# A change to a kernel

A Trainium2 kernel in Tile. Each change is traced through the code before it is run; then its result is given, and at the end why.

## The kernel

This version passes the check below. Parts that the changes do not touch are left out, as marked.

~~~python
from contextlib import ExitStack
import concourse.bass as bass
import concourse.tile as tile
from concourse import mybir
from concourse._compat import with_exitstack
F32 = mybir.dt.float32
BF16 = mybir.dt.bfloat16
AF = mybir.ActivationFunctionType
ALU = mybir.AluOpType
ENGINES = (
    mybir.EngineType.PE, mybir.EngineType.DVE, mybir.EngineType.Activation,
    mybir.EngineType.Pool, mybir.EngineType.SP,
)
P = 128
NB, H, W, DM = 8, 48, 48, 96
L = H * W
DIN = 192
NS = 16
NLAYER = 4
# ... lines 20 to 26 left out
EDGE = 4 * W
QUAD = 4
ROWS = 10
CHUNKS = [(r * W, min(ROWS, H - r) * W) for r in range(0, H, ROWS)]
NCH = len(CHUNKS)
BANK = 512
SCAN = 16 * W
SCANS = [(s, min(SCAN, L - s)) for s in range(0, L, SCAN)]
EROWS = 3
ECHUNKS = [(r * W, min(EROWS, H - r) * W) for r in range(0, H, EROWS)]
C_CONVW, C_CONVB, C_DTB, C_ALOG, C_D, C_G, C_B = 0, 9, 10, 14, 78, 82, 83
# ... lines 38 to 41 left out
    o, at = {}, 0
# ... lines 43 to 53 left out
def ss2d_layers_kernel(ctx: ExitStack, tc: tile.TileContext, x_in, consts, weights, out):
    nc = tc.nc
    cpool = ctx.enter_context(tc.tile_pool(name="const", bufs=1))
    wpool = ctx.enter_context(tc.tile_pool(name="w", bufs=2))
    dpool = ctx.enter_context(tc.tile_pool(name="diag", bufs=1))
    upool = ctx.enter_context(tc.tile_pool(name="u", bufs=4))
    ddpool = ctx.enter_context(tc.tile_pool(name="dd", bufs=2))
    ypool = ctx.enter_context(tc.tile_pool(name="y", bufs=1))
    rpool = ctx.enter_context(tc.tile_pool(name="brow", bufs=2))
    cbpool = ctx.enter_context(tc.tile_pool(name="cb", bufs=9))
# ... lines 64 to 69 stand in the diff
    dram = ctx.enter_context(tc.tile_pool(name="dram", bufs=2, space=bass.MemoryType.DRAM))
    pacc = ctx.enter_context(tc.tile_pool(name="pacc", bufs=1, space=bass.MemoryType.PSUM))
    pb = ctx.enter_context(tc.tile_pool(name="pb", bufs=2, space=bass.MemoryType.PSUM))
    psum = ctx.enter_context(tc.tile_pool(name="psum", bufs=2, space=bass.MemoryType.PSUM))
# ... lines 74 to 76 left out
    ident = cst[:, 0:P]
    mean_w = cst[:, P : 2 * P]
    group_w = cst[0:DM, 2 * P : 2 * P + DM]
# ... lines 80 to 83 left out
    ln_eps = cpool.tile([P, 1], F32, name="ln_eps")
# ... lines 85 to 90 left out
    PARTS = 3
# ... lines 92 to 95 left out
    for b in range(2):
# ... lines 97 to 102 left out
        nc.vector.tensor_copy(
            pick2[:, :, 64 * b : 64 * b + 64],
            sel[: 2 * NR, b, :].unsqueeze(2).to_broadcast([2 * NR, NS, 64]),
        )
    nc.vector.tensor_copy(pick, sel[:NR, 0, :])
    mine = cpool.tile([P, 2], F32, name="mine")
# ... lines 109 to 117 stand in the diff
            self.rank = r = RANKS[l]
            self.nx = nx(r)
            cols, n = weight_columns(r)
            wt = wpool.tile([P, n], F32, name=f"w_{l}", tag="w")
            nc.sync.dma_start(wt, weights[l])
            part = {k: wt[:, a:b] for k, (a, b) in cols.items()}
            self.inw = part["inw"][0:DM]
            self.xp = part["xp"].rearrange("p (t f m) -> p t f m", t=2, f=2)
            self.dtw = part["dtw"].rearrange("p (k d) -> p k d", k=4)
            self.outw = part["outw"].rearrange("p (t c) -> p t c", t=2)
            self.par = part["par"].rearrange("p (t c) -> p t c", t=2)
            self.diag = None
        def derive(self):
# ... lines 131 to 144 stand in the diff
                mybir.AxisListType.X, ALU.max,
            )
            self.dsum = wpool.tile([P, 2], F32, name=f"dsum_{l}", tag="dsum")
# ... lines 148 to 158 stand in the diff
        def column(self, t, c):
            return self.par[:, int(t == 2), c : c + 1]
    layers = {}
    xs = {}
    state = {}
# ... lines 164 to 167 left out
    def silu(o, i, **kw):
        with tc.issue_after(nc.scalar.activation(o, i, AF.Silu, **kw).ins):
            nc.scalar.preload_act_table_set("natural_log_exp_and_others")
    def bank():
        return psum.tile([P, BANK], F32, name="ps", tag="ps")
# ... lines 173 to 183 stand in the diff
        def padded(name):
            pad = tmp.tile([P, H + 2, W + 2], F32, name=name, tag="tmp")
            nc.gpsimd.memset(pad[:, 0 : H + 2 : H + 1, :], 0.0)
            nc.gpsimd.memset(pad[:, 1 : H + 1, 0 : W + 2 : W + 1], 0.0)
# ... lines 188 to 194 stand in the diff
                ps = bank()
                for j in range(9):
                    dy, dx = divmod(j, 3)
                    nc.tensor.matmul(
                        ps[:, :m],
                        ly.diag[:, int(t == 2), j, :],
                        pad[:, r0 + dy : r0 + dy + nr, dx : dx + W],
# ... lines 202 to 242 stand in the diff
            yield from ly.derive()
        pad2 = padded(f"pad2_{l}_{p}")
# ... lines 245 to 266 stand in the diff
                nc.sync.dma_start(x, src[b])
            for _ in range(4):
                yield
            st = sm1.tile([DM, NCH, 6], F32, name="st", tag="st")
            for i, (c0, m) in enumerate(CHUNKS):
                nc.vector.bn_stats(st[:, i, :], x[:, c0 : c0 + m])
                if i % 2 == 1:
                    yield
            mv = sm1.tile([DM, 2], F32, name="mv", tag="mv")
# ... lines 276 to 298 stand in the diff
            q0 = 64 * b
            for c0, m in CHUNKS:
                r0, nr = c0 // W, m // W
                rows = slice(1 + r0, 1 + r0 + nr)
                ps = bank()
# ... lines 304 to 310 stand in the diff
                ps = bank()
# ... lines 312 to 318 stand in the diff
                )
# ... lines 320 to 379 stand in the diff
        c.dts = sm2.tile([64, SCAN], F32, name="dts", tag="dts")
        for b in c.batches:
            q0 = 32 * b if c.t == 2 else 0
# ... lines 383 to 386 left out
    def prepare(c):
        l, p, t, ph, d = c.l, c.p, c.t, c.ph, c.d
        ly, s = layers[l], state[l, p]
# ... lines 390 to 443 left out
    def pieces(m):
        return [(z, min(BANK, m - z)) for z in range(0, m, BANK)]
    def columns_of(l, t, ph, d, n):
        k = ph + 2 * d
        return layers[l].a[:, int(t == 2), k * NS + n : k * NS + n + 1]
    def picked(t, n):
# ... lines 450 to 459 stand in the diff
    class Chunk:
        def __init__(self, l, p, t, ph, d, i, group):
            self.l, self.p, self.t, self.ph, self.d, self.group = l, p, t, ph, d, group
            self.c0, self.m = SCANS[i if d == 0 else len(SCANS) - 1 - i]
            self.first, self.last = i == 0, i == len(SCANS) - 1
            self.batches = range(2) if t == 2 else (t,)
            self.brow = self.acc = self.dts = None
            self.cb, self.da, self.rq, self.b = {}, {}, {}, {}
# ... lines 468 to 495 left out
        def load(self, n):
            s, m, at = state[self.l, self.p], self.m, slice(self.c0, self.c0 + self.m)
            if n == 0:
                self.brow = rpool.tile([2 * NR, SCAN], BF16, name="brow", tag="brow")
# ... lines 500 to 506 stand in the diff
            for b in self.batches:
                o = cb[64 * b : 64 * b + 64] if self.t == 2 else cb
                rows = s["xd"][self.ph, b, row : row + 1, at]
                nc.sync.dma_start(
                    o[:, :m], rows.to_broadcast([64 if self.t == 2 else P, m])
                )
# ... lines 513 to 534 left out
        def scan(self, n):
            m = self.m
            way = (lambda z: z) if self.d == 0 else (lambda z: z[:, ::-1])
            carries = self.group["carry"]
            start = 0.0 if self.first else carries[:, n : n + 1]
            da, c = self.da.pop(n), self.cb[n][:, :m]
# ... lines 541 to 547 stand in the diff
            else:
                h = self.rq.pop(n)
                nc.vector.tensor_mul(b, h, b)
                nc.vector.tensor_tensor_scan(
                    way(h), ones.to_broadcast([P, m]), way(b), start, ALU.mult, ALU.add
                )
                nc.gpsimd.tensor_mul(c, c, da)
            nc.gpsimd.tensor_mul(c, c, h)
# ... lines 556 to 595 stand in the diff
            self.c0, self.m = 0 if d == 0 else L - EDGE, EDGE
            self.at = slice(self.c0, self.c0 + EDGE)
            self.first, self.last = ph == d == 0, ph == d == 1
            self.batches = range(2) if t == 2 else (t,)
            self.brow = self.acc = self.dts = None
            self.cb, self.da, self.rq, self.b = {}, {}, {}, {}
# ... lines 602 to 618 left out
        def load(self, i):
            s = state[self.l, self.p]
            if i == 0:
                self.brow = rpool.tile([2 * NR, SCAN], BF16, name="brow", tag="brow")
# ... lines 623 to 629 stand in the diff
            self.cb[i] = cb = self.quad(cb)
            for b in self.batches:
                o = cb[64 * b : 64 * b + 64] if self.t == 2 else cb
                rows = s["xd"][self.ph, b, row : row + QUAD, self.at]
                nc.sync.dma_start(
                    o, rows.unsqueeze(0).to_broadcast([64 if self.t == 2 else P, QUAD, EDGE])
                )
        def decay(self, i):
            self.da[i] = da = self.quad(apool.tile([P, SCAN], F32, name="da", tag="da"))
            for j in range(QUAD):
                nc.scalar.activation(
                    da[:, j, :], self.dl, AF.Exp,
                    scale=columns_of(self.l, self.t, self.ph, self.d, QUAD * i + j),
                )
        def spread(self, i):
# ... lines 645 to 648 left out
            self.b[i] = b = self.quad(b, 2 * BANK // QUAD)
            for j in range(QUAD):
                k, w = picked(self.t, QUAD * i + j)
                nc.tensor.matmul(b[:, j, :], w, self.brow[:k, :EDGE], start=True, stop=True)
        def scan(self, i):
# ... lines 654 to 660 stand in the diff
                    way(h[:, j, :]), ones.to_broadcast([P, EDGE]), way(b[:, j, :]), 0.0,
                    ALU.mult, ALU.add,
                )
            nc.gpsimd.tensor_mul(c, c, self.da.pop(i))
            nc.gpsimd.tensor_mul(c, c, h)
        def add_up(self, i):
            if i == 0:
                self.acc = pacc.tile([P, 2 * BANK], F32, name="acc", tag="acc")
            c = self.cb.pop(i)
            for j in range(QUAD):
                nc.tensor.matmul(
                    self.acc[:, :EDGE], ident, c[:, j, :],
# ... lines 673 to 679 stand in the diff
                s["y", t] = ypool.tile([P, L], F32, name=f"y_{l}_{p}_{t}", tag="y")
                nc.scalar.activation(
                    s["y", t], s["u"][t], AF.Copy,
                    scale=layers[l].dsum[:, int(t == 2) : int(t == 2) + 1],
                )
            y, acc = s["y", t], self.acc[:, :EDGE]
            if self.ph == 0:
                v = y[:, self.at]
            else:
                w0 = self.at.start // H
                v = y.rearrange("p (h w) -> p w h", w=W)[:, w0 : w0 + EDGE // H, :]
                acc = acc.rearrange("p (w h) -> p w h", h=H)
            nc.vector.tensor_add(v, v, acc)
            if self.last:
                if t == 0:
                    s["yd"] = dram.tile([3, P, L], F32, name=f"yd_{l}_{p}", tag="yd")
                nc.sync.dma_start(s["yd"][t], y)
    def epilogue(l, p):
        ly, s = layers[l], state[l, p]
        gn, yd, src = s["gn"], s["yd"], x_store(l, p)
        dst = x_store(l + 1, p) if l + 1 < NLAYER else None
# ... lines 701 to 715 stand in the diff
        def load(i):
            at = slice(ECHUNKS[i][0], sum(ECHUNKS[i]))
            x = sm2.tile([DM, 2, EM], F32, name="ex", tag="ex")
            nc.sync.dma_start(x, src[:, :, at].rearrange("b c m -> c b m"))
            y = sm2.tile([P, 3, EM], F32, name="ey", tag="ey")
            nc.sync.dma_start(y, yd[:, :, at].rearrange("t p m -> p t m"))
            loaded[i] = x, y
        load(0)
        for _ in range(3):
            yield
        for i, (c0, m) in enumerate(ECHUNKS):
# ... lines 727 to 755 stand in the diff
                nc.scalar.activation(
                    yc[:, ts, :], yc[:, ts, :], AF.Identity,
                    bias=ly.column(t, C_B), scale=ly.column(t, C_G),
# ... lines 759 to 764 left out
            for b in range(2):
                nc.tensor.matmul(
                    ps[half(b), 2, :], ly.inw[:, DIN + P : 2 * DIN], xn[:, b, :],
                    start=True, stop=True,
# ... lines 769 to 812 stand in the diff
    def keep_order(a, b):
        last = {}
        info = mybir.DependencyInfo(mybir.DependencyClass.NoSync, mybir.DependencyReason.DATA)
        for i in tc._region_blocks()[0].instructions[a:b]:
            if i.engine in ENGINES:
                if i.engine in last:
                    tc.add_manual_dep(i, last[i.engine], info, reason="order")
                last[i.engine] = i.name
    groups = [(t, ph, d) for t in range(3) for ph in range(2) for d in range(2)]
    LAG = 4
    LOADS, DECAYS = 3, 2
    def run(pairs, short):
# ... lines 825 to 837 left out
        def begin(l, p):
            if l not in layers:
                layers[l] = Layer(l)
            return prologue(l, p, l in short)
        todo = list(units())
        def get_ready(k):
# ... lines 844 to 850 left out
            if k < len(todo):
                (l, p, _), c, n = todo[k]
                if n == 0 and c.first and l not in short:
                    c.group["carry"] = capool.tile([P, NS], F32, name="carry", tag="carry")
                c.spread(n)
            early(DECAYS, "weigh")
            for i in range(k + DECAYS if k else 1, min(k + DECAYS + 1, len(todo))):
                todo[i][1].decay(todo[i][2])
# ... lines 859 to 865 stand in the diff
        for k, ((l, p, unit), c, n) in enumerate(todo):
            at = pairs.index((l, p))
            following = pairs[at + 1] if at + 1 < len(pairs) else None
            if l in short and unit == 0:
                mark()
            per = NS // QUAD if l in short else NS
# ... lines 872 to 885 stand in the diff
                drain(coming)
            if n == 10 and coming_to + 1 < len(chunks):
# ... lines 888 to 893 stand in the diff
            if k >= LAG:
                (bl, bp, _), b, bn = todo[k - LAG]
                b.add_up(bn)
# ... lines 897 to 909 stand in the diff
    keep_order(*marks[:2])
    every = sm1.tile([P, 1], F32, name="every", tag="every")
    nc.vector.tensor_reduce(every, faded, mybir.AxisListType.X, ALU.min)
    ps = bank()
# ... lines 914 to 916 left out
    with tc.If(nc.values_load(again, min_val=0, max_val=1) > 0):
# ... lines 918 to 931 left out
    inw, cw, cb, xp, dtw, dtb, alog, ds, g, b, outw = (
        np.asarray(inputs[pre + n], dtype=np.float32) for n in names
    )
    r = RANKS[l]
    if l == 3:
        inw, outw = inw.T, outw.T
        xp = np.stack([xp.T] * 4)
# ... lines 939 to 946 left out
        for ph in range(2)
    ]
    par = np.concatenate(
        [
            cw.reshape(DIN, 9),
            cb.reshape(DIN, 1),
            dtb.T,
            alog.transpose(1, 0, 2).reshape(DIN, 4 * NS),
# ... lines 955 to 960 left out
    cols, n = weight_columns(r)
# ... lines 962 to 985 left out
    args = {
        n: nc.dram_tensor(n, a.shape, mybir.dt.from_np(a.dtype), kind="ExternalInput").ap()
        for n, a in arrays.items()
    }
# ... lines 990 to 997 left out
~~~

## The check

Each version is built for the chip and then run in the instruction-level simulator with its race detector on. The run must end, and the outputs must be finite and agree with the reference within bounds. A version can fail by a data race, a semaphore race, a deadlock, NaN or inf, wrong values, a read of memory that it has not written, or a refusal by the build. The simulator fills memory that was never written with NaN and refuses most reads of bytes that still belong to an earlier tile. Tile gives a tile its slot at its first write; tiles of one tag take their slots in the order in which the code first writes them, while other ready work may be reordered; a deadlock over slots is found when the kernel is built.

## Change 1, to the kernel above

~~~diff
--- before.py
+++ after.py
@@ -64,6 +64,7 @@
     bbpool = ctx.enter_context(tc.tile_pool(name="bb", bufs=3))
     apool = ctx.enter_context(tc.tile_pool(name="da", bufs=5))
     capool = ctx.enter_context(tc.tile_pool(name="carry", bufs=2))
+    gnpool = ctx.enter_context(tc.tile_pool(name="gn", bufs=3))
     tmp = ctx.enter_context(tc.tile_pool(name="tmp", bufs=3))
     sm1 = ctx.enter_context(tc.tile_pool(name="sm1", bufs=1))
     sm2 = ctx.enter_context(tc.tile_pool(name="sm2", bufs=2))
@@ -109,9 +110,19 @@
     nc.vector.tensor_reduce(
         mine, ident.rearrange("p (b q) -> p b q", b=2), mybir.AxisListType.X, ALU.add
     )
-    mean_2 = cpool.tile([P, 2, P], F32, name="mean_2")
+    off = cpool.tile([P, P], F32, name="off")
+    nc.scalar.activation(off, mean_w, AF.Copy, scale=-1.0)
+    off_2 = cpool.tile([P, 2, P], F32, name="off_2")
+    off_22 = cpool.tile([P, P], F32, name="off_22")
     for b in range(2):
-        nc.vector.tensor_scalar_mul(mean_2[:, b, :], mean_w, mine[:, b : b + 1])
+        nc.scalar.activation(off_2[:, b, :], off, AF.Copy, scale=mine[:, b : b + 1])
+        nc.scalar.copy(off_22[:, 64 * b : 64 * b + 64], off_2[:, b, 0:64])
+    centre = cpool.tile([P, P], F32, name="centre")
+    nc.vector.tensor_add(centre, ident, off)
+    centre_22 = cpool.tile([P, P], F32, name="centre_22")
+    nc.vector.tensor_add(centre_22, ident, off_22)
+    minus_group = cpool.tile([DM, DM], F32, name="minus_group")
+    nc.scalar.activation(minus_group, group_w, AF.Copy, scale=-1.0)
     class Layer:
         def __init__(self, l):
             self.l = l
@@ -131,14 +142,14 @@
             l = self.l
             self.outw_2 = wpool.tile([P, 2, DM], F32, name=f"outw2_{l}", tag="outw2")
             for b in range(2):
-                nc.vector.tensor_scalar_mul(
-                    self.outw_2[:, b, :], self.outw[:, 1, :], mine[:, b : b + 1]
+                nc.scalar.activation(
+                    self.outw_2[:, b, :], self.outw[:, 1, :], AF.Copy, scale=mine[:, b : b + 1]
                 )
             yield
             self.a = wpool.tile([P, 2, 4 * NS], F32, name=f"a_{l}", tag="a")
             nc.scalar.activation(self.a, self.par[:, :, C_ALOG : C_ALOG + 4 * NS], AF.Exp)
-            yield
-            nc.vector.tensor_scalar_mul(self.a, self.a, -1.0)
+            nc.scalar.activation(self.a, self.a, AF.Copy, scale=-1.0)
+            yield
             self.amax = wpool.tile([P, 2, 4], F32, name=f"amax_{l}", tag="amax")
             nc.vector.tensor_reduce(
                 self.amax, self.a.rearrange("p t (k n) -> p t k n", n=NS),
@@ -148,11 +159,18 @@
             nc.vector.tensor_reduce(
                 self.dsum, self.par[:, :, C_D : C_D + 4], mybir.AxisListType.X, ALU.add
             )
+            yield
+            self.skip = wpool.tile([P, 2, P], F32, name=f"skip_{l}", tag="skip")
+            for t in range(2):
+                nc.scalar.activation(
+                    self.skip[:, t, :], ident, AF.Copy, scale=self.dsum[:, t : t + 1]
+                )
             self.diag = dpool.tile([P, 2, 9, P], F32, name=f"diag_{self.l}", tag="diag")
             for t in range(2):
                 for j in range(9):
-                    nc.vector.tensor_scalar_mul(
-                        self.diag[:, t, j, :], ident, self.par[:, t, C_CONVW + j : C_CONVW + j + 1]
+                    nc.scalar.activation(
+                        self.diag[:, t, j, :], ident, AF.Copy,
+                        scale=self.par[:, t, C_CONVW + j : C_CONVW + j + 1],
                     )
                     if j % 3 == 2:
                         yield
@@ -173,11 +191,12 @@
     def ends(z):
         return z.rearrange("... (a m) -> ... a m", m=EDGE)[..., 0 : L // EDGE : L // EDGE - 1, :]
     place = {"tiles": 3}
+    GATED = "gated"
     def prologue(l, p, short=False):
         ly = layers[l]
-        gn = sm2.tile([DM, 2, 2], F32, name=f"gn_{l}_{p}", tag="gn")
+        gn = gnpool.tile([DM, 2, 2], F32, name=f"gn_{l}_{p}", tag="gn")
         xd = dram.tile([2, 2, ly.nx, L], F32, name=f"xd_{l}_{p}", tag=f"xd{ly.rank}")
-        xb = dram.tile([2, 2, PARTS, 3 * NS, L], BF16, name=f"xb_{l}_{p}", tag="xb")
+        xb = dram.tile([2, 2, PARTS, 2, NS, L], BF16, name=f"xb_{l}_{p}", tag="xb")
         u = [None, None, None]
         state[l, p] = {"gn": gn, "xd": xd, "xb": xb, "u": u}
         src = x_store(l, p)
@@ -188,7 +207,7 @@
             return pad
         def convolve(pad, t):
             while place["tiles"] < t:
-                yield
+                yield GATED
             u[t] = upool.tile([P, L], F32, name=f"u_{l}_{p}_{t}", tag="u")
             for c0, m in CHUNKS:
                 r0, nr = c0 // W, m // W
@@ -202,41 +221,13 @@
                         start=(j == 0),
                         stop=(j == 8),
                     )
-                    if j % 2 == 0:
-                        yield
-                silu(u[t][:, c0 : c0 + m], ps[:, :m], bias=ly.column(t, C_CONVB))
-                yield
-        def split(xt, jobs):
-            rows = slice(2 * ly.rank, 2 * ly.rank + 3 * NS)
-            held, steps = {}, {}
-            def first(i, c0, m, to):
-                held[i] = parts, rest = (
-                    sm2.tile([ly.nx, PARTS, SCAN // 2], BF16, name="parts", tag="parts"),
-                    sm2.tile([ly.nx, SCAN // 2], F32, name="rest", tag="rest"),
-                )
-                nc.scalar.copy(parts[:, 0, :m], xt[:, c0 : c0 + m])
-            def second(i, c0, m, to):
-                parts, rest = held[i]
-                nc.gpsimd.tensor_sub(rest[:, :m], xt[:, c0 : c0 + m], parts[:, 0, :m])
-            def third(i, c0, m, to):
-                parts, rest = held[i]
-                nc.scalar.copy(parts[:, 1, :m], rest[:, :m])
-            def fourth(i, c0, m, to):
-                parts, rest = held[i]
-                nc.gpsimd.tensor_sub(parts[:, 2, :m], rest[:, :m], parts[:, 1, :m])
-            def store(i, c0, m, to):
-                parts, rest = held.pop(i)
-                for z, o in to:
-                    nc.sync.dma_start(
-                        o.rearrange("k n t -> n k t"), parts[rows, :, z : z + o.shape[-1]]
-                    )
-            for i, job in enumerate(jobs):
-                for at, part in ((0, first), (1, second), (4, third), (5, fourth), (7, store)):
-                    steps.setdefault(4 * i + at, []).append((part, (i, *job)))
-            for i in range(max(steps) + 1):
-                for part, args in steps.get(i, ()):
-                    part(*args)
-                yield
+                    yield True
+                nc.scalar.activation(
+                    u[t][:, c0 : c0 + m], ps[:, :m], AF.Identity, bias=ly.column(t, C_CONVB)
+                )
+            yield
+            silu(u[t], u[t])
+            yield
         if ly.diag is None:
             for _ in range(4):
                 yield
@@ -245,22 +236,32 @@
         for b in range(2):
             x = tmp.tile([DM, L], F32, name=f"x_{l}_{p}_{b}", tag="tmp")
             if l == 0:
-                for c0, m in CHUNKS:
-                    q = m // 4
-                    ld = sm1.tile([P, 4, DM], F32, name="ld", tag="ld")
+                loaded = []
+                def load(c0, m):
+                    ld = sm2.tile([P, 4, DM], F32, name="ld", tag="ld")
                     nc.sync.dma_start(
-                        ld[:q],
+                        ld[: m // 4],
                         x_in[2 * p + b, c0 : c0 + m, :].rearrange("(q j) c -> q j c", j=4),
                     )
+                    loaded.append(ld)
+                load(*CHUNKS[0])
+                load(*CHUNKS[1])
+                for _ in range(3):
+                    yield
+                for i, (c0, m) in enumerate(CHUNKS):
+                    q, ld = m // 4, loaded[i]
                     ps = bank()
                     for j in range(4):
                         nc.tensor.transpose(
                             ps[0:DM, j * q : (j + 1) * q], ld[:q, j, :], ident[:q, :q]
                         )
+                    yield True
                     nc.scalar.copy(
                         x[:, c0 : c0 + m].rearrange("c (q j) -> c j q", j=4),
                         ps[0:DM, :m].rearrange("c (j q) -> c j q", j=4),
                     )
+                    if i + 2 < NCH:
+                        load(*CHUNKS[i + 2])
                     yield
                 nc.sync.dma_start(src[b], x)
             else:
@@ -276,23 +277,21 @@
             nc.vector.bn_aggr(mv, st.rearrange("p a b -> p (a b)"))
             yield
             ps = bank()
-            nc.tensor.matmul(ps[0:DM, 0:1], group_w, mv[:, 0:1], start=True, stop=True)
-            yield
+            nc.tensor.matmul(ps[0:DM, 0:1], minus_group, mv[:, 0:1], start=True, stop=True)
+            yield True
             mg = sm1.tile([DM, 1], F32, name="mg", tag="mg")
-            nc.vector.tensor_copy(mg, ps[0:DM, 0:1])
+            nc.scalar.copy(mg, ps[0:DM, 0:1])
             dv = sm1.tile([DM, 1], F32, name="dv", tag="dv")
-            nc.vector.tensor_sub(dv, mv[:, 0:1], mg)
-            nc.vector.tensor_mul(dv, dv, dv)
-            nc.vector.tensor_add(dv, dv, mv[:, 1:2])
+            nc.scalar.activation(dv, mv[:, 0:1], AF.Square, bias=mg)
+            nc.scalar.activation(dv, dv, AF.Identity, bias=mv[:, 1:2])
             yield
             ps = bank()
             nc.tensor.matmul(ps[0:DM, 0:1], group_w, dv, start=True, stop=True)
-            yield
+            yield True
             scale, shift = gn[:, b, 0:1], gn[:, b, 1:2]
             nc.scalar.activation(scale, ps[0:DM, 0:1], AF.Ln, bias=gn_eps[0:DM])
             nc.scalar.activation(scale, scale, AF.Exp, scale=-0.5)
-            nc.vector.scalar_tensor_tensor(shift, mg, -1.0, scale, ALU.mult, ALU.mult)
-            yield
+            nc.scalar.activation(shift, mg, AF.Copy, scale=scale)
             nc.scalar.activation(x, x, AF.Identity, bias=shift, scale=scale)
             yield
             pad = padded(f"pad_{l}_{p}_{b}")
@@ -304,7 +303,7 @@
                 nc.tensor.matmul(
                     ps[:, :m], ly.inw[:, 0:P], x[:, c0 : c0 + m], start=True, stop=True
                 )
-                yield
+                yield True
                 nc.scalar.copy(
                     pad[:, rows, 1 : W + 1], ps[:, :m].rearrange("p (r w) -> p r w", w=W)
                 )
@@ -312,7 +311,7 @@
                 nc.tensor.matmul(
                     ps[q0 : q0 + 64, :m], ly.inw[:, P:DIN], x[:, c0 : c0 + m], start=True, stop=True
                 )
-                yield
+                yield True
                 nc.scalar.copy(
                     pad2[q0 : q0 + 64, rows, 1 : W + 1],
                     ps[q0 : q0 + 64, :m].rearrange("p (r w) -> p r w", w=W),
@@ -320,60 +319,105 @@
             yield
             yield from convolve(pad, b)
         yield from convolve(pad2, 2)
+        steps = {}
+        def later(i, held, f, *args):
+            steps.setdefault(i, []).append((held, f, args))
+        def parts_of(o, ph, b, src, dst, rows, m):
+            got = {}
+            def fetch():
+                got["raw"] = raw = sm1.tile([P, L // 4], F32, name="raw", tag="raw")
+                for d in range(2):
+                    nc.sync.dma_start(raw[rows * d : rows * d + rows, :m], src(d))
+            def first():
+                got["parts"] = parts = sm1.tile([P, PARTS, L // 4], BF16, name="parts", tag="parts")
+                nc.scalar.copy(parts[: 2 * rows, 0, :m], got["raw"][: 2 * rows, :m])
+            def second():
+                raw, at = got["raw"], slice(0, 2 * rows)
+                nc.gpsimd.tensor_sub(raw[at, :m], raw[at, :m], got["parts"][at, 0, :m])
+            def third():
+                nc.scalar.copy(got["parts"][: 2 * rows, 1, :m], got["raw"][: 2 * rows, :m])
+            def fourth():
+                parts, at = got["parts"], slice(0, 2 * rows)
+                nc.gpsimd.tensor_sub(parts[at, 2, :m], got["raw"][at, :m], parts[at, 1, :m])
+            def store():
+                for d in range(2):
+                    nc.sync.dma_start(dst(d), got["parts"][rows * d : rows * d + rows, :, :m])
+            for i, f in ((0, fetch), (3, first), (4, second), (7, third), (8, fourth), (11, store)):
+                later(o + i, False, f)
+        def project(ps, ph, b, half, z, o):
+            q = slice(64 * b, 64 * b + 64)
+            w = ly.xp[:, 0, ph, :] if half == 0 else ly.xp[q, 1, ph, :]
+            z = z(u[b]) if half == 0 else z(u[2])[q]
+            nc.tensor.matmul(ps[: ly.nx, o], w, z, start=(half == 0), stop=(half == 1))
+        def x_projection(i, ph, b):
+            o, got = 12 * i, {}
+            def put(ps, c0, m):
+                if "xt" not in got:
+                    got["xt"] = tmp.tile([ly.nx, L], F32, name=f"xt_{l}_{p}_{ph}_{b}", tag="tmp")
+                xt, r0, nr = got["xt"], c0 // W, m // W
+                if ph == 0:
+                    nc.scalar.copy(xt[:, c0 : c0 + m], ps[: ly.nx, :m])
+                else:
+                    nc.scalar.copy(
+                        xt.rearrange("p (w h) -> p h w", h=H)[:, r0 : r0 + nr, :],
+                        ps[: ly.nx, :m].rearrange("p (r w) -> p r w", w=W),
+                    )
+            def mul(half, c0, m):
+                if half == 0:
+                    got["ps"] = bank()
+                project(got["ps"], ph, b, half, lambda z: z[:, c0 : c0 + m], slice(0, m))
+            for j, (c0, m) in enumerate(CHUNKS):
+                later(o + 2 * j, True, mul, 0, c0, m)
+                later(o + 2 * j + 1, True, mul, 1, c0, m)
+                later(o + 2 * j + 2, False, lambda *a: put(got["ps"], *a), c0, m)
+            later(o + 11, False, lambda: nc.sync.dma_start(xd[ph, b], got["xt"]))
+            row = 2 * ly.rank
+            parts_of(
+                o + 15, ph, b,
+                lambda d: xd[ph, b, row + 2 * NS * d : row + 2 * NS * d + NS, :].rearrange(
+                    "n (q m) -> (n q) m", q=4
+                ),
+                lambda d: xb[ph, b, :, d].rearrange("k n (q m) -> (n q) k m", q=4),
+                4 * NS, L // 4,
+            )
+        def x_projection_of_ends(i, ph, b):
+            o, got = 9 * i, {}
+            def mul():
+                got["ps"] = ps = bank()
+                for e in range(2):
+                    def end(z):
+                        if ph == 0:
+                            return z[:, e * (L - EDGE) : e * (L - EDGE) + EDGE]
+                        w0 = e * (W - EDGE // H)
+                        return z.rearrange("p (h w) -> p w h", w=W)[:, w0 : w0 + EDGE // H, :]
+                    for half in range(2):
+                        project(ps, ph, b, half, end, slice(e * EDGE, e * EDGE + EDGE))
+            def put():
+                xt = tmp.tile([ly.nx, 2 * EDGE], F32, name=f"xe_{l}_{p}_{ph}_{b}", tag="tmp")
+                nc.scalar.copy(xt, got["ps"][: ly.nx, : 2 * EDGE])
+                nc.sync.dma_start(
+                    ends(xd[ph, b]), xt.rearrange("n (e m) -> n e m", e=2)
+                )
+            later(o, True, mul)
+            later(o + 1, False, put)
+            row = 2 * ly.rank
+            def end(d):
+                return slice(0, EDGE) if d == 0 else slice(L - EDGE, L)
+            parts_of(
+                o + 5, ph, b,
+                lambda d: xd[ph, b, row + 2 * NS * d : row + 2 * NS * d + NS, end(d)],
+                lambda d: xb[ph, b, :, d, :, end(d)].rearrange("k n m -> n k m"),
+                NS, EDGE,
+            )
         for ph in range(2):
             for b in range(2):
-                q = slice(64 * b, 64 * b + 64)
-                if short:
-                    xt = tmp.tile([ly.nx, 2 * EDGE], F32, name=f"xe_{l}_{p}_{ph}_{b}", tag="tmp")
-                    ps = bank()
-                    for e in range(2):
-                        o = ps[: ly.nx, e * EDGE : (e + 1) * EDGE]
-                        for i, (w, z) in enumerate(
-                            ((ly.xp[:, 0, ph, :], u[b]), (ly.xp[q, 1, ph, :], u[2][q]))
-                        ):
-                            if ph == 0:
-                                z = z[:, e * (L - EDGE) : e * (L - EDGE) + EDGE]
-                            else:
-                                z = z.rearrange("p (h w) -> p w h", w=W)
-                                z = z[:, e * (W - EDGE // H) : e * (W - EDGE // H) + EDGE // H, :]
-                            nc.tensor.matmul(o, w, z, start=(i == 0), stop=(i == 1))
-                    yield
-                    nc.scalar.copy(xt, ps[: ly.nx, : 2 * EDGE])
-                    nc.sync.dma_start(
-                        ends(xd[ph, b]), xt.rearrange("n (e m) -> n e m", e=2)
-                    )
-                    yield
-                    yield from split(xt, [(0, 2 * EDGE, [
-                        (e * EDGE, xb[ph, b, :, :, e * (L - EDGE) : e * (L - EDGE) + EDGE])
-                        for e in range(2)
-                    ])])
-                    continue
-                xt = tmp.tile([ly.nx, L], F32, name=f"xt_{l}_{p}_{ph}_{b}", tag="tmp")
-                for c0, m in CHUNKS:
-                    r0, nr = c0 // W, m // W
-                    ps = bank()
-                    nc.tensor.matmul(
-                        ps[: ly.nx, :m], ly.xp[:, 0, ph, :], u[b][:, c0 : c0 + m],
-                        start=True, stop=False,
-                    )
-                    nc.tensor.matmul(
-                        ps[: ly.nx, :m], ly.xp[q, 1, ph, :], u[2][q, c0 : c0 + m],
-                        start=False, stop=True,
-                    )
-                    yield
-                    if ph == 0:
-                        nc.scalar.copy(xt[:, c0 : c0 + m], ps[: ly.nx, :m])
-                    else:
-                        nc.scalar.copy(
-                            xt.rearrange("p (w h) -> p h w", h=H)[:, r0 : r0 + nr, :],
-                            ps[: ly.nx, :m].rearrange("p (r w) -> p r w", w=W),
-                        )
-                yield
-                nc.sync.dma_start(xd[ph, b], xt)
-                yield from split(xt, [
-                    (z, SCAN // 2, [(0, xb[ph, b, :, :, z : z + SCAN // 2])])
-                    for z in range(0, L, SCAN // 2)
-                ])
+                (x_projection_of_ends if short else x_projection)(2 * ph + b, ph, b)
+        for i in range(max(steps) + 1):
+            held = False
+            for holds, f, args in steps.get(i, ()):
+                f(*args)
+                held = held or holds
+            yield held
     HALF = SCAN // 2
     def load_dt(c):
         r = layers[c.l].rank
@@ -450,10 +494,12 @@
         if t == 2:
             return 2 * NR, pick2[:, n, :]
         return NR, pick[:, n : n + 1].to_broadcast([NR, P])
-    late_act, late_dve = [], []
+    late_act, late_sums = [], []
     def collected():
-        while late_dve:
-            late_dve.pop(0)()
+        some = bool(late_sums)
+        while late_sums:
+            late_sums.pop(0)()
+        return some
     def catch_up():
         while late_act:
             nc.scalar.copy(*late_act.pop(0))
@@ -500,7 +546,7 @@
                 for j, b in enumerate(self.batches):
                     nc.sync.dma_start(
                         self.brow[NR * j : NR * j + NR, :m],
-                        s["xb"][self.ph, b, :, 2 * NS * self.d : 2 * NS * self.d + NS, at],
+                        s["xb"][self.ph, b, :, self.d, :, at],
                     )
             row = 2 * layers[self.l].rank + 2 * NS * self.d + NS + n
             self.cb[n] = cb = cbpool.tile([P, SCAN], F32, name="cb", tag="cb")
@@ -541,7 +587,6 @@
             b = self.b.pop(n)[:, :m]
             if not self.pooled(n):
                 nc.vector.tensor_mul(b, self.du, b)
-            collected()
             if self.l < NLAYER - 1:
                 h = b if self.pooled(n) else da
                 nc.vector.tensor_tensor_scan(way(h), way(da), way(b), start, ALU.mult, ALU.add)
@@ -556,40 +601,48 @@
             if not self.last:
                 end = m - 1 if self.d == 0 else 0
                 late_act.append((carries[:, n : n + 1], h[:, end : end + 1]))
+        def halves(self, z):
+            return z.rearrange("p (a m) -> p a m", a=2)
+        def y_part(self, y):
+            if self.ph == 0:
+                return self.halves(y[:, self.c0 : self.c0 + self.m])
+            w0, nw = self.c0 // H, self.m // H
+            return y.rearrange("p (h w) -> p w h", w=W)[:, w0 : w0 + nw, :].rearrange(
+                "p (a w) h -> p a w h", a=2
+            )
         def add_up(self, n):
+            l, t, s = self.l, self.t, state[self.l, self.p]
             if n == 0:
-                self.acc = pacc.tile([P, 2 * BANK], F32, name="acc", tag="acc")
-            c = self.cb.pop(n)
-            for z, zm in pieces(self.m):
+                self.acc = pacc.tile([P, 2, BANK], F32, name="acc", tag="acc")
+                if self.ph == self.d == 0:
+                    w, z = layers[l].skip[:, int(t == 2), :], s["u"][t]
+                else:
+                    w, z = ident, s["y", t]
+                for a in range(2):
+                    nc.tensor.matmul(
+                        self.acc[:, a, : self.m // 2], w, self.y_part(z)[:, a],
+                        start=True, stop=False,
+                    )
+            c = self.halves(self.cb.pop(n)[:, : self.m])
+            for a in range(2):
                 nc.tensor.matmul(
-                    self.acc[:, z : z + zm], ident, c[:, z : z + zm],
-                    start=(n == 0), stop=(n == NS - 1),
+                    self.acc[:, a, : self.m // 2], ident, c[:, a, :],
+                    start=False, stop=(n == NS - 1),
                 )
             if n == NS - 1:
-                late_dve.append(self.collect)
+                late_sums.append(self.collect)
         def collect(self):
-            l, p, t = self.l, self.p, self.t
-            s, m, at = state[l, p], self.m, slice(self.c0, self.c0 + self.m)
-            acc = self.acc[:, :m]
-            if self.ph == 0:
-                if self.d == 0:
-                    if self.first:
-                        s["y", t] = ypool.tile([P, L], F32, name=f"y_{l}_{p}_{t}", tag="y")
-                    nc.vector.scalar_tensor_tensor(
-                        s["y", t][:, at], s["u"][t][:, at],
-                        layers[l].dsum[:, int(t == 2) : int(t == 2) + 1], acc, ALU.mult, ALU.add,
-                    )
-                else:
-                    nc.vector.tensor_add(s["y", t][:, at], s["y", t][:, at], acc)
-                return
-            y = s["y", t]
-            r0, nr = self.c0 // H, m // H
-            yv = y.rearrange("p (h w) -> p w h", w=W)[:, r0 : r0 + nr, :]
-            nc.vector.tensor_add(yv, yv, acc.rearrange("p (w h) -> p w h", h=H))
-            if self.d == 1 and self.last:
+            l, p, t, s = self.l, self.p, self.t, state[self.l, self.p]
+            if self.ph == self.d == 0 and self.first:
+                s["y", t] = ypool.tile([P, L], F32, name=f"y_{l}_{p}_{t}", tag="y")
+            acc = self.acc[:, :, : self.m // 2]
+            if self.ph == 1:
+                acc = acc.rearrange("p a (w h) -> p a w h", h=H)
+            nc.scalar.copy(self.y_part(s["y", t]), acc)
+            if self.ph == self.d == 1 and self.last:
                 if t == 0:
                     s["yd"] = dram.tile([3, P, L], F32, name=f"yd_{l}_{p}", tag="yd")
-                nc.sync.dma_start(s["yd"][t], y)
+                nc.sync.dma_start(s["yd"][t], s["y", t])
     class Edge:
         def __init__(self, l, p, t, ph, d):
             self.l, self.p, self.t, self.ph, self.d = l, p, t, ph, d
@@ -623,7 +676,7 @@
                 for j, b in enumerate(self.batches):
                     nc.sync.dma_start(
                         self.brow[NR * j : NR * j + NR, :EDGE],
-                        s["xb"][self.ph, b, :, 2 * NS * self.d : 2 * NS * self.d + NS, self.at],
+                        s["xb"][self.ph, b, :, self.d, :, self.at],
                     )
             row = 2 * layers[self.l].rank + 2 * NS * self.d + NS + QUAD * i
             cb = cbpool.tile([P, SCAN], F32, name="cb", tag="cb")
@@ -654,7 +707,6 @@
             way = (lambda z: z) if self.d == 0 else (lambda z: z[:, ::-1])
             b, h, c = self.b.pop(i), self.rq.pop(i), self.cb[i]
             nc.vector.tensor_mul(b, self.du.unsqueeze(1).to_broadcast([P, QUAD, EDGE]), b)
-            collected()
             nc.vector.tensor_mul(b, h, b)
             for j in range(QUAD):
                 nc.vector.tensor_tensor_scan(
@@ -673,7 +725,7 @@
                     start=(i == j == 0), stop=(QUAD * i + j == NS - 1),
                 )
             if QUAD * i + QUAD == NS:
-                late_dve.append(self.collect)
+                late_sums.append(self.collect)
         def collect(self):
             l, p, t, s = self.l, self.p, self.t, state[self.l, self.p]
             if self.first:
@@ -701,15 +753,16 @@
         EM = EROWS * W
         def half(b):
             return slice(64 * b, 64 * b + 64)
-        def over_channels(ps, z, tiles):
+        def over_channels(ps, z, own, own_2, tiles):
             for t in tiles:
-                for b in range(2) if t == 2 else (t,):
-                    o = ps[half(b), t, :] if t == 2 else ps[:, t, :]
-                    cols = slice(0, 64) if t == 2 else slice(0, P)
-                    nc.tensor.matmul(o, mean_w[:, cols], z[:, b, :], start=True, stop=False)
-                    nc.tensor.matmul(
-                        o, mean_2[:, b, cols], z[:, 2, :], start=False, stop=True
-                    )
+                if t < 2:
+                    nc.tensor.matmul(ps[:, t, :], own, z[:, t, :], start=True, stop=False)
+                    nc.tensor.matmul(ps[:, t, :], off_2[:, t, :], z[:, 2, :], start=False, stop=True)
+                    continue
+                for b in range(2):
+                    o = ps[half(b), 2, :]
+                    nc.tensor.matmul(o, off[:, 0:64], z[:, b, :], start=True, stop=False)
+                    nc.tensor.matmul(o, own_2[:, half(b)], z[:, 2, :], start=False, stop=True)
         def three():
             return bank()[:, : 3 * EM].rearrange("p (t m) -> p t m", t=3)
         loaded = {}
@@ -727,29 +780,28 @@
             at = slice(c0, c0 + m)
             x, y = loaded.pop(i)
             ps = three()
-            over_channels(ps, y, (0, 1))
-            yield
-            over_channels(ps, y, (2,))
+            over_channels(ps, y, centre, centre_22, (0, 1))
+            yield True
+            over_channels(ps, y, centre, centre_22, (2,))
             xn = sm1.tile([DM, 2, EM], F32, name="exn", tag="exn")
             for b in range(2):
                 nc.scalar.activation(
                     xn[:, b, :], x[:, b, :], AF.Identity,
                     bias=gn[:, b, 1:2], scale=gn[:, b, 0:1],
                 )
-            yield
+            yield True
             yc = sm1.tile([P, 3, EM], F32, name="eyc", tag="eyc")
-            nc.vector.tensor_sub(yc, y, ps)
-            yield
-            nc.scalar.activation(y, yc, AF.Square)
+            nc.scalar.copy(yc, ps)
+            nc.scalar.activation(y, ps, AF.Square)
             yield
             ps = three()
-            over_channels(ps, y, (0, 1))
-            yield
-            over_channels(ps, y, (2,))
-            yield
-            nc.scalar.activation(ps, ps, AF.Ln, bias=ln_eps)
+            over_channels(ps, y, off, off_22, (0, 1))
+            yield True
+            over_channels(ps, y, off, off_22, (2,))
+            yield True
+            nc.scalar.activation(ps, ps, AF.Ln, bias=ln_eps, scale=-1.0)
             nc.scalar.activation(ps, ps, AF.Exp, scale=-0.5)
-            yield
+            yield True
             nc.vector.tensor_mul(yc, yc, ps)
             yield
             for t, ts in ((0, slice(0, 2)), (2, slice(2, 3))):
@@ -769,44 +821,62 @@
                 )
             if i + 1 < len(ECHUNKS):
                 load(i + 1)
-            yield
+            yield True
             silu(ps, ps)
-            yield
+            yield True
             nc.vector.tensor_mul(yc, yc, ps)
             yield
-            ps = bank()[0:DM, : 2 * EM].rearrange("p (b m) -> p b m", b=2)
+            if dst is not None:
+                ps = bank()[0:DM, : 2 * EM].rearrange("p (b m) -> p b m", b=2)
+                for b in range(2):
+                    nc.tensor.matmul(
+                        ps[:, b, :], ident[0:DM, 0:DM], x[:, b, :], start=True, stop=False
+                    )
+                    nc.tensor.matmul(
+                        ps[:, b, :], ly.outw[:, 0, :], yc[:, b, :], start=False, stop=False
+                    )
+                    nc.tensor.matmul(
+                        ps[:, b, :], ly.outw_2[:, b, :], yc[:, 2, :], start=False, stop=True
+                    )
+                yield True
+                nc.scalar.copy(x, ps)
+                yield
+                nc.sync.dma_start(dst[:, :, at].rearrange("b c m -> c b m"), x)
+                continue
+            q = m // 2
+            ps = bank()[:q, : 4 * DM].rearrange("q (h b c) -> q h b c", h=2, b=2)
+            for h in range(2):
+                z = slice(h * q, h * q + q)
+                for b in range(2):
+                    o = ps[:, h, b, :]
+                    nc.tensor.matmul(o, x[:, b, z], ident[0:DM, 0:DM], start=True, stop=False)
+                    nc.tensor.matmul(o, yc[:, b, z], ly.outw[:, 0, :], start=False, stop=False)
+                    nc.tensor.matmul(o, yc[:, 2, z], ly.outw_2[:, b, :], start=False, stop=True)
+            yield True
+            st = sm2.tile([P, 4, DM], F32, name="eo", tag="ld")
+            st = st[:q].rearrange("q (h b) c -> q h b c", h=2)
+            nc.scalar.copy(st, ps)
             for b in range(2):
-                nc.tensor.matmul(
-                    ps[:, b, :], ly.outw[:, 0, :], yc[:, b, :], start=True, stop=False
-                )
-                nc.tensor.matmul(
-                    ps[:, b, :], ly.outw_2[:, b, :], yc[:, 2, :], start=False, stop=True
-                )
-            yield
-            nc.vector.tensor_add(x, x, ps)
-            yield
-            if dst is not None:
-                nc.sync.dma_start(dst[:, :, at].rearrange("b c m -> c b m"), x)
-            if dst is None:
-                q = m // 4
-                for b in range(2):
-                    ps = bank()
-                    for j in range(4):
-                        nc.tensor.transpose(
-                            ps[:q, j * DM : (j + 1) * DM], x[:, b, j:m:4], ident[0:DM, 0:DM]
-                        )
-                    st = sm1.tile([EM // 4, 4, DM], F32, name="eo", tag="ld")
-                    nc.scalar.copy(st[:q], ps[:q, : 4 * DM].rearrange("q (j c) -> q j c", j=4))
-                    nc.sync.dma_start(
-                        out[2 * p + b, at, :].rearrange("(q j) c -> q j c", j=4), st[:q]
-                    )
-                    yield
+                nc.sync.dma_start(
+                    out[2 * p + b, at, :].rearrange("(h q) c -> q h c", h=2), st[:, :, b, :]
+                )
+            yield
         del state[l, p]
     def drain(g):
         for _ in g:
             pass
     def step(g):
-        return next(g, StopIteration) is not StopIteration
+        next(g, None)
+    class Side:
+        def __init__(self, g=(), total=1):
+            self.g, self.total, self.made, self.held = iter(g), total, 0, False
+    def side_step(*sides):
+        for s in sorted(sides, key=lambda s: (not s.held, s.made / s.total)):
+            got = next(s.g, s)
+            s.held = got is True
+            if got is not s and got is not GATED:
+                s.made += 1
+                return
     marks = []
     def mark():
         marks.append(len(tc._region_blocks()[0].instructions))
@@ -859,7 +929,8 @@
         drain(begin(*pairs[0]))
         chunks = list(dict.fromkeys(c for _, c, _ in todo))
         drain(prepare(chunks[0]))
-        behind = ahead = coming = iter(())
+        behind = ahead = Side()
+        coming = iter(())
         done = None
         mark()
         get_ready(0)
@@ -872,14 +943,14 @@
             all_units = len(groups) * (per if l in short else len(SCANS) * per)
             place["tiles"] = 3 * unit // all_units
             if done:
-                behind, done = epilogue(*done), None
-            if unit == LAG:
-                ahead = begin(*following) if following else iter(())
+                behind, done = Side(epilogue(*done), 210), None
+            if unit == LAG and following:
+                ahead = Side(begin(*following), 280)
             if n == 0:
                 drain(coming)
                 if unit + per == all_units:
-                    drain(behind)
-                    drain(ahead)
+                    drain(behind.g)
+                    drain(ahead.g)
                 coming_to = chunks.index(c) + 1
                 coming = prepare(chunks[coming_to]) if coming_to < len(chunks) else iter(())
             if n == max(0, per - 1 - DECAYS):
@@ -888,6 +959,7 @@
                 z = chunks[coming_to + 1]
                 if (z.l, z.p) == (l, p):
                     load_dt(z)
+            busy = collected()
             get_ready(k + 1)
             catch_up()
             c.scan(n)
@@ -897,13 +969,13 @@
                 if todo[k - LAG + 1][0][:2] != (bl, bp):
                     done = bl, bp
             step(coming)
-            for _ in range(10 if l in short else 1):
-                if not step(behind):
-                    step(ahead)
+            for _ in range(10 if l in short else 0 if busy else 1):
+                side_step(behind, ahead)
         for _, c, n in todo[-LAG:]:
+            collected()
             c.add_up(n)
-            collected()
             catch_up()
+        collected()
         drain(epilogue(*pairs[-1]))
     last = NLAYER - 1
     run([(l, p) for l in range(NLAYER) for p in range(NPAIR)], (last,))
~~~

### Trace

1. Hunks in order.
 - New pool `gn`, 3 slots.
 - Constants `off`, `off_2`, `off_22`, `centre`, `centre_22`, `minus_group` replace `mean_2`.
 - `derive`: scalings move to ScalarE, and `skip` [P,2,P] is new.
 - `xb` becomes [2,2,PARTS,2,NS,L].
 - `convolve`: one SiLU per tile, and the yields gain `GATED` and `True`.
 - `split` is replaced by `parts_of` with `raw` and `parts` in sm1.
 - Layer-0 loads use two `ld` slots.
 - Group norm moves to ScalarE.
 - The x projection becomes a table of steps.
 - `acc` becomes [P,2,BANK], seeded by a matmul and copied out by ScalarE.
 - Epilogue: centring and the residual go through TensorE, and the last layer's output is produced transposed.
 - Driver: `Side`/`side_step` interleave epilogue and prologue; `collected()` moves.

2. Constants. `mine[p,b]` is 1 where p lies in half b. `off_2[:,b]` is therefore -mean_w on the rows of half b, and `off_22` has columns 64b..64b+63 from it. For t=0: `centre`ᵀ·z0 + `off_2[:,0]`ᵀ·z2 = z0 minus the mean over z0 and the first half of z2. For t=2, b=1: `off[:,0:64]` on z1 plus `centre_22[:, 64:128]` on z2 gives z2's upper half minus the mean over z1 and the upper half of z2. In the second call the sums are the negated variance, and `AF.Ln, bias=ln_eps, scale=-1.0` restores the sign. Consistent.

3. Group norm. `minus_group` gives mg = -mean. `Square` with bias mg gives (m-mean)², `Identity` adds the variance. `shift = Copy(mg, scale=scale)` = -mean·scale. The old code had the same value. `Copy` with a pointer scale is within what the Trainium skill's ScalarE page ("ScalarE: Activation LUTs") describes: func(scale·in+bias) with immediate or per-partition scale.

4. Does `xb` hold the right rows under the new index? Full layers: row = 2·rank, source d takes rows row+32d..row+32d+15 of `xd`, viewed as (n q)=64 partitions of 576. d=0 fills partitions 0-63, d=1 fills 64-127, so `[:2*rows]` is all 128. The store writes `xb[ph,b,:,d]` through the same (n q) split, since 2304 = 4·576. The reader takes `[..., self.d, :, at]`, shape [3,16,m] as before. Short layers: rows=16, m=192, `end(d)` is the first 192 columns for d=0 and the last for d=1, exactly the `at` of `Edge`. `xd` ends are stored at o+1 and fetched at o+5, after the write in program order. All bytes read are written.

5. Split arithmetic. parts0 = bf16(raw); raw -= parts0; parts1 = bf16(raw); parts2 = raw - parts1. Same three-way split, with `raw` reused as the rest.

6. Step table by hand, i=0, full: step 0 mul half 0, step 1 mul half 1, step 2 put of chunk 0 and then mul of chunk 1. Would `put(got["ps"])` see the new bank? At index 2 the put was appended in trip j=0, before trip j=1's mul, so it runs first. Last put at 10, DMA at 11, next projection at 12. Parts: fetch 15, store 26, next fetch 27. Short: spacing 9, fetch 5, fourth 13, next fetch 14; `parts` store 16, next `parts` 17. One slot suffices for each.

7. `acc`. m is 768 on all three scans, so halves of 384 fp32 each lie in their own bank. n=0: the seed has start=True, then ident·c has start=False; n=15 has stop=True. The seed for ph=d=0 is `skip`·u = dsum·u; otherwise ident·y. Is y complete when seeded? At k the add_up of n=15 appends `collect`; at k+1 `busy = collected()` runs before add_up of n=0. In the tail `collected()` also precedes `add_up`. Every later chunk reads and overwrites its own y columns, so nothing is counted twice. For ph=1 w0=c0/48 and 16 columns split as 2×8, with 8·48=384 on both sides.

8. Single-slot `y`: t+1's first write waits for the store of t, which collect issued earlier. `u[t]` is read by add_up only for ph=d=0, well before `place["tiles"]` passes t. The final drain happens at unit=all-per, where tiles=2, so `convolve(pad2, 2)` is not gated and the drain ends.

9. Interleaving. Three pairs are now alive: epilogue p-1, current p, prologue p+1. `gn` has 3 slots. `xd` and `xb` are needed only by current and next; `yd` by epilogue and current. Weight tiles: current (l,3) with prologue (l+1,0) needs two layers, as does the turn after it. The epilogue's generator body first runs after `collected()`, so `yd[2]` was stored.

10. Could the two `ps` slots deadlock, since `keep_order` fixes each engine's order? A generator holding a bank yields `True` and sorts first, so the other side allocates nothing until it lets go. Tested: convolve yields True after j=8 too, then reads the bank and takes another in one step; both projection copies read before the next `bank()`; epilogue banks yield True until Exp is read by `tensor_mul`, and until the silu result is consumed. The second slot remains for `prepare`, whose lines are left out. A `GATED` side holds no bank. No cycle appears in print.

11. Output path. q=72; `ps[:q]` holds 4·96=384 fp32 in one bank. Each (h,b) group starts, accumulates three matmuls and stops before the next start, so the bank-wide clearing of bits that the Trainium skill's PSUM page warns of destroys no open sum. x[:,b,z]ᵀ·ident is the residual transposed. The output view (h q) matches z = h·q. `eo` shares tag `ld` with layer 0's loads, same shape, not live together.

12. Layer-0 loads: chunk i+2 is loaded after chunk i's transposes are emitted; `loaded[i]` exists for i=0..4. In range.

13. Space, bytes per partition: constants +2432, `skip` +2048, raw and parts +5760 against -7680 for the old ones, `ld` +1536, gn +32: about +4.1 KB. The total cannot be formed, as weight and constant sizes are left out. PSUM stays at 2+4+2 banks if `pb` tiles are two banks as their views indicate.

14. Legality: ScalarE reads PSUM, and what it writes there is fp32; the new GpSimd instructions touch only `raw` and `parts` in SBUF; DMA sides step partitions in dim 0 only. `copy` with [p,a,w,h] has three free dims.

15. Weighing: no certain fault found. The riskiest new access is the seed matmul's read of `s["y", t]`, closed by `busy = collected()` ahead of `b.add_up(bn)`. Remaining risks are SBUF growth and bank order with the unseen `prepare`. The forecast is a pass.

Verdict before the run: it passes the check (chance of passing: 77 in 100).

### Result

The version passed the check. It also gave the right result on a Trainium2 chip.

## Why change 1 passed

A near version deadlocked:

~~~text
DeadlockException: Deadlock detected!
Tile gn_0_2_10330 (needed by I-11083, InstActivation from kernel.py::291) is waiting for a slot of tag 'gn' of pool 'sm2' (bufs=2); all of that tag's slots are held by gn_0_0_148, gn_0_1_817.
Tile ps_11104 (needed by I-11105, InstMatmult from kernel.py::759) is waiting for a slot of tag 'ps' (without tag= or offset=, a tile's tag is its name) of pool 'psum' (bufs=2); all of that tag's slots are held by ps_11066, ps_11081.
[cut]
~~~

From that version to this one (the hunks that bear on the fault; 6 others are left out):

~~~diff
--- before.py
+++ after.py
@@ -65,4 +65,5 @@
     apool = ctx.enter_context(tc.tile_pool(name="da", bufs=5))
     capool = ctx.enter_context(tc.tile_pool(name="carry", bufs=2))
+    gnpool = ctx.enter_context(tc.tile_pool(name="gn", bufs=3))
     tmp = ctx.enter_context(tc.tile_pool(name="tmp", bufs=3))
     sm1 = ctx.enter_context(tc.tile_pool(name="sm1", bufs=1))
@@ -194,5 +195,5 @@
     def prologue(l, p, short=False):
         ly = layers[l]
-        gn = sm2.tile([DM, 2, 2], F32, name=f"gn_{l}_{p}", tag="gn")
+        gn = gnpool.tile([DM, 2, 2], F32, name=f"gn_{l}_{p}", tag="gn")
         xd = dram.tile([2, 2, ly.nx, L], F32, name=f"xd_{l}_{p}", tag=f"xd{ly.rank}")
         xb = dram.tile([2, 2, PARTS, 2, NS, L], BF16, name=f"xb_{l}_{p}", tag="xb")
~~~

The easiest break is the number of pairs alive at once. Under `side_step(behind, ahead)`, the epilogue of one pair advances alternately with the prologue of the pair two later, while the middle pair is scanned. Each owns a `gn`: the epilogue still reads `gn[:, b, 0:1]` and `gn[:, b, 1:2]` in every chunk, the middle pair's waits for its own epilogue, and the new prologue writes a third. The line that holds is `gnpool = ctx.enter_context(tc.tile_pool(name="gn", bufs=3))`, with `gn = gnpool.tile(...)`.

The near version took `gn` from `sm2` with `bufs=2`. Its message names that state: `gn_0_2_10330` waits, and `gn_0_0_148` and `gn_0_1_817` hold both slots. The first can be freed only after epilogue instructions that come later in the fixed order. The wait of `ps_11104` for a bank is likely a consequence, with the readers of `ps_11066` and `ps_11081` at or behind the blocked activation: the first write of `gn` is the `AF.Ln` activation, which itself reads a `ps` bank. The message is cut before it shows this.

The kernel before the change lived with two slots because `if not step(behind):` let `ahead` advance only once the epilogue was exhausted. The deciding rule, that a tile waits at its first write until a slot of its tag is free, comes from the stated check and the message. The near version gave no program, so its chip behaviour does not arise.

The trace in hindsight. The forecast was right. Step 9 decided it: it counts "epilogue p-1, current p, prologue p+1" and gives `gn` three slots, though without following which read keeps the first slot held. One step is too wide: step 10 says "`keep_order` fixes each engine's order", but `keep_order(*marks[:2])` covers only the instructions between the first two marks. The byte sums of step 13 (+4128), the step table of step 6 and the two halves of 384 in step 7 recount correctly.

The pass settles the open SBUF total and the bank order against `prepare`, whose lines are left out. The two-bank width of the `pb` tiles in step 13 rested on unseen lines; the build shows only that the whole fits.

To carry over. When a change lets two generators that used to run one after the other advance alternately, recount for each pool tag how many owners are alive from first write to last read, and compare that with `bufs`.
